# A change to a kernel

A Trainium2 kernel in raw Bass. Each change is traced through the code before it is run; then its result is given, and at the end why.

## The inputs

The reference program's inputs, by name, type and shape:

~~~text
x: float32 [1, 256, 1024]
ctx_4096: float32 [1, 4096, 1024]
L0_xattn_Wq: float32 [1024, 1024]
L0_xattn_bq: float32 [1024]
L0_xattn_Wk: float32 [1024, 1024]
L0_xattn_bk: float32 [1024]
L0_attn_Wq_down: float32 [1024, 128]
L0_attn_Wq_up: float32 [128, 1024]
L0_attn_Wq_rope: float32 [1024, 8192]
L0_attn_Wkv_down: float32 [1024, 128]
L0_attn_Wk_up: float32 [128, 1024]
L0_attn_Wv_up: float32 [128, 1024]
L0_attn_Wk_rope: float32 [1024, 64]
L0_attn_Wo: float32 [1024, 1024]
L0_ffn_W1: float32 [4096, 1024]
L0_ffn_b1: float32 [4096]
L0_ffn_W2: float32 [1024, 4096]
L0_ffn_b2: float32 [1024]
~~~

## The kernel

This version passes the check below. Parts that the changes do not touch are left out, as marked.

~~~python
import math
from contextlib import ExitStack
import concourse.bass as bass
from concourse import mybir
ALU = mybir.AluOpType
ACT = mybir.ActivationFunctionType
AX = mybir.AxisListType
F32 = mybir.dt.float32
F32R = mybir.dt.float32r
BF16 = mybir.dt.bfloat16
F16 = mybir.dt.float16
ds = bass.ds
P = 128
HALF = 512
CH = 4
# ... lines 16 to 20 left out
ROPE, HEAD, NHEADS, LATENT = 64, 8, 128, 128
GROUP = 4
SLOTS = 3
class Chain:
    def __init__(self, eng, sem, base=0):
        self.eng, self.sem, self.base, self.n = eng, sem, base, 0
    def __call__(self, ins):
        self.n += 1
        ins.then_inc(self.sem, 1)
        self.eng.wait_ge(self.sem, self.base + self.n)
def f32(ap):
    return ap.bitcast(F32)
def product(pe, out, left, right, start, stop):
    (lh, ll), (rh, rl) = left, right
    pe.matmul(out, lh, rh, start=start, stop=False, skip_group_check=True)
    pe.matmul(out, lh, rl, start=False, stop=False, skip_group_check=True)
    return pe.matmul(out, ll, rh, start=False, stop=stop, skip_group_check=True)
def build(nc, x, ctx_in, Wq, bq, Wk, bk, Wqd, Wqu, Wqr, Wkvd, Wku, Wvu, Wkr, Wo, W1, b1, W2, b2, out):
    _, T, D = x.shape
    _, S, _ = ctx_in.shape
    F = W1.shape[0]
    QT, KT = T // P, D // P
    NCTX = S // HALF
    NF = F // P
    NG = NHEADS // GROUP
    GC = GROUP * ROPE
# ... lines 47 to 52 left out
    ctx_t = ctx_in.rearrange("a (c p t) d -> (a c) p t d", c=NCTX, t=CH)
    rope_t = Wqr.rearrange("(k p) n -> p k n", p=P)
# ... lines 55 to 58 left out
    w2_flat = W2.rearrange("(p r) n -> p (r n)", r=KT)
    top = ExitStack()
    with top:
        def sb(scope, name, shape, dt=F32):
            return scope.enter_context(nc.sbuf_tensor(name, shape, dt))
        def sem(name):
            return top.enter_context(nc.semaphore(name))
        bank = [top.enter_context(nc.psum_tensor(f"bank{i}", [P, HALF], F32)) for i in range(8)]
        ring = [sb(top, f"ring{i}", [P, CH * D]) for i in range(2)]
        xr = sb(top, "xr", [P, QT, D])
        ident = sb(top, "ident", [P, P])
# ... lines 70 to 73 left out
        stats = sb(top, "stats", [P, QT, 2, 6])
# ... lines 75 to 81 left out
        am2 = sb(top, "am2", [P, KT * CH])
        ring_ready = [sem(f"ring_ready{i}") for i in range(2)]
        in_x = [sem(f"in_x{t}") for t in range(QT)]
        in_bias, in_down, in_up = sem("in_bias"), sem("in_down"), sem("in_up")
        consts = sem("consts")
        ln_chain, ln_var, ln_sqrt, ln_y = sem("ln_chain"), sem("ln_var"), sem("ln_sqrt"), sem("ln_y")
        out_done = sem("out_done")
        def raw(i, t=CH):
            return ring[i][:, :].rearrange("p (t d) -> p t d", t=t)
        def rope_raw(i):
            return ring[i][:, 0:KT * GC].rearrange("p (k n) -> p k n", k=KT)
        def load(sp, i, view, src):
            sp.dma_start(view, src).then_inc(ring_ready[i], 16)
        def landed(eng, i, n):
            eng.wait_ge(ring_ready[i], n * 16 + 16)
        USE_WQ, USE_WK, USE_SCORES, USE_ATTEND, USE_ROPE = 0, 1, 2, 6, 10
        NW = NG + 2
        USE_W1 = USE_ROPE + NW // 2
        USE_W2 = USE_W1 + 4
        def load_exp(act, value):
# ... lines 102 to 110 stand in the diff
        def layernorm_root(act, n, t):
            act.wait_ge(ln_var, n * QT + t + 1)
            act.activation(lnv[:, 1, t:t + 1], lnv[:, 0, t:t + 1], ACT.Sqrt).then_inc(ln_sqrt, 1)
        def layernorm_factor(dve, n, t):
            link = Chain(dve, ln_chain, (n * QT + t) * LN_LINKS + 4)
# ... lines 116 to 121 left out
        def layernorm_rows(dve, n, t, ynat):
            dve.tensor_scalar(ynat[:, t, :], xr[:, t, :], mv[:, t, 0:1], lnv[:, 6, t:t + 1],
                              ALU.subtract, ALU.mult).then_inc(ln_y, 1)
# ... lines 125 to 135 left out
        with xs:
            WT_h = [sb(xs, f"xa_WT_h{i}", [P, KT, HALF], F32R) for i in range(2)]
            WT_l = [sb(xs, f"xa_WT_l{i}", [P, KT, HALF], F32R) for i in range(2)]
            scores = sb(xs, "scores", [P, QT, S])
# ... lines 140 to 145 left out
            nbias = sb(xs, "nbias", [P, QT])
            def nat_h(i):
                return WT_h[i][:, :, :].rearrange("p k n -> p (k n)").rearrange("p (t d) -> p t d", t=CH)
            def nat_l(i):
                return WT_l[i][:, :, :].rearrange("p k n -> p (k n)").rearrange("p (t d) -> p t d", t=CH)
# ... lines 151 to 156 left out
            IN_Q, IN_SCORES, IN_ATTEND = 8, 3, 2
            BEFORE_ATTEND = IN_Q + IN_SCORES * NCTX
            def load_panel(sp, q, b, src):
                sp.wait_ge(panel_max, q + 1)
                sp.dma_start(panel[b][:, :], src).then_inc(panel_ready[b], 16)
            def maximum_panel(dve, b, uses, out):
                dve.wait_ge(panel_ready[b], uses * 16 + 16)
                dve.tensor_reduce(out, panel[b][:, :], axis=AX.X, op=ALU.max, apply_absolute_value=True).then_inc(panel_max, 1)
# ... lines 165 to 169 left out
            def attend_panels(i, b):
                at = BEFORE_ATTEND + IN_ATTEND * b
                return [(i * 4 + (at + p), p % 2, i * 2 + (at + p) // 2) for p in range(IN_ATTEND)]
# ... lines 173 to 361 left out
            n_hi, n_dve, n_pool = sem("n_hi"), sem("n_dve"), sem("n_pool")
            def high_rows(act, b, n):
                landed(act, b, n)
                for j in range(CH):
                    act.activation(nat_h(b)[:, j, :], raw(b)[:, j, :], ACT.Copy).then_inc(n_hi, 1)
            def low_rows(eng, c1, b, js, done):
                for j in js:
                    eng.wait_ge(n_hi, c1 * CH + (j + 1))
                    eng.tensor_tensor(nat_l(b)[:, j, :], raw(b)[:, j, :], f32(nat_h(b)[:, j, :]), ALU.subtract).then_inc(done, 1)
            sb_ready, sb_hi, sb_lo = sem("sb_ready"), sem("sb_hi"), sem("sb_lo")
            s_ready, s_out, s_max = sem("s_ready"), sem("s_out"), sem("s_max")
# ... lines 373 to 375 left out
                def load_panels(i, b, which):
                    c = i * 2 + b
                    sources = (w2_flat[:, ds(c * (2 * D), D)], w2_flat[:, ds(c * (2 * D) + D, D)], w1_rows(c + IN_Q))
                    for p in which:
                        q, buf, _ = scores_panels(i, b)[p]
                        load_panel(sp, q, buf, sources[p])
# ... lines 382 to 395 left out
                def turn(b, k):
                    for j in range(CH):
                        last = pe.transpose(bank[k % 4][:, j * P:(j + 1) * P],
                                            raw(b)[:, j, k * P:(k + 1) * P], ident[:, :])
                    last.then_inc(sb_ready, 1)
# ... lines 401 to 459 left out
            def scores_gpsimd(pool):
                low_rows(pool, 0, 0, (2, 3), n_pool)
# ... lines 462 to 502 left out
            down_kr = ring[1][:, KT * GC:KT * GC + KT * P].rearrange("p (k n) -> p k n", k=KT)
            down_q = ring[0][:, KT * GC:2 * KT * GC].rearrange("p (k n) -> p k n", k=KT)
            at = ExitStack()
            with at:
                prob = [sb(at, f"prob{i}", [P, QT, HALF]) for i in range(2)]
                pt_h = [sb(at, f"pt_h{i}", [P, CH, T], F32R) for i in range(2)]
                pt_l = [sb(at, f"pt_l{i}", [P, CH, T], F32R) for i in range(2)]
                sums = sb(at, "sums", [P, QT, NCTX])
                den = sb(at, "den", [P, QT])
                rden = sb(at, "rden", [P, QT])
# ... lines 513 to 712 stand in the diff
        sw1, rw1 = sb(top, "sw1", [P, NF]), sb(top, "rw1", [P, NF])
# ... lines 714 to 719 left out
        onat = sb(top, "onat", [P, QT, D])
        oT = onat[:, :, :].rearrange("p t d -> p (t d)").rearrange("p (k q) -> p k q", k=KT)
        ml = ExitStack()
        with ml:
# ... lines 724 to 743 left out
            d_hi, d_lo = sem("d_hi"), sem("d_lo")
            e_ready, e_out, kr_hi, kr_lo, k_spread = sem("e_ready"), sem("e_out"), sem("kr_hi"), sem("kr_lo"), sem("k_spread")
            v_ready, v_hi, v_lo = sem("v_ready"), sem("v_hi"), sem("v_lo")
# ... lines 747 to 752 stand in the diff
                    sp.dma_start(content_dram[i][tiles, s * P:(s + 1) * P, :].rearrange("t p q -> p t q"),
                                 f32(part[i][:, tiles, :])).then_inc(stored[u], 16)
            w_hi, w_lo = sem("w_hi"), sem("w_lo")
# ... lines 756 to 761 stand in the diff
                landed(pool, g % 2, USE_ROPE + g // 2)
                h, l, r = wh[g % 2], wl[g % 2], rope_raw(g % 2)
                for i in range(2):
                    pool.tensor_copy(half_of(h, i), half_of(r, i)).then_inc(w_hi, 1)
                for i in range(2):
                    pool.wait_ge(w_hi, g * 2 + i + 1)
# ... lines 768 to 782 stand in the diff
                    for b in range(QBUF):
# ... lines 784 to 794 stand in the diff
                    for b in range(QBUF):
                        pool.tensor_copy(kmix[96:100, b * GROUP:(b + 1) * GROUP, :],
                                         ident[96:100, 96:100].unsqueeze(2).to_broadcast([GROUP, GROUP, T])).then_inc(cleared, 1)
                    pool.wait_ge(cleared, 2 * QBUF + 1)
                    for kt in range(QT):
# ... lines 800 to 807 stand in the diff
                            pe.wait_ge(d_lo, i + 1)
                            pe.wait_ge(yt_lo, k // 2 + 1)
                            last = product(pe, bank[(6, 4, 5)[i]][:, 0:T],
                                           (down_h[:, k, i * P:(i + 1) * P], down_l[:, k, i * P:(i + 1) * P]),
                                           (act_h[0][:, k, :], act_l[0][:, k, :]), k == 0, k == KT - 1)
                        last.then_inc(e_ready, 1)
# ... lines 814 to 827 left out
                    for kt in range(QT):
# ... lines 829 to 840 stand in the diff
                                       bank[kk][:, :], ACT.Copy).then_inc(yt_hi, 1)
                    act.wait_ge(in_up, 48)
                    for dst, w in zip(by_dim, (up_q, up_k)):
                        act.activation(dst[:, :, :, :], w[:, :].rearrange("p (t h d) -> p t d h", h=HT, d=HEAD), ACT.Copy).then_inc(perm, 1)
                    load_exp(act, ident[:, 0:1])
# ... lines 846 to 851 left out
                    for n in range(KT):
                        u, i = n // 2, n % 2
                        act.wait_ge(con_ready, n + 1)
                        act.activation(con_h[i][:, 2 * u:2 * u + 2, :].rearrange("p k q -> p (k q)"),
                                       bank[4 + n % 4][:, :], ACT.Copy).then_inc(con_hi, 1)
                    for kt in range(QT):
# ... lines 858 to 866 stand in the diff
                        dve.wait_ge(d_hi, i + 1)
                        dve.tensor_tensor(down_l[:, :, i * P:(i + 1) * P], downs[i],
                                          f32(down_h[:, :, i * P:(i + 1) * P]), ALU.subtract).then_inc(d_lo, 1)
# ... lines 870 to 899 left out
            val_mid, val_ready, pv_ready = sem("val_mid"), sem("val_ready"), sem("pv_ready")
# ... lines 901 to 904 left out
            RSQRT = float(HEAD + ROPE) ** -0.5
# ... lines 906 to 959 left out
            with ExitStack() as hd:
# ... lines 961 to 1025 left out
                def heads_tensor(pe):
                    def rope_q(g, pair, k0):
                        if not valid(g):
                            return
# ... lines 1030 to 1036 stand in the diff
                            last = product(pe, bank[pair][:, 0:T],
                                           (wh[b][:, k, pair * P:(pair + 1) * P], wl[b][:, k, pair * P:(pair + 1) * P]),
# ... lines 1039 to 1041 left out
                    def scores_q(g, h):
                        if not valid(g):
                            return
# ... lines 1045 to 1050 stand in the diff
                            pe.wait_ge(q_cp, n // 2 + 1)
                        if n >= 2:
# ... lines 1053 to 1191 left out
                    def exps(g, h):
                        if not valid(g):
                            return
                        n = g * GROUP + h
                        act.wait_ge(st_ready, n + 1)
                        act.activation(bank[5 + h % 2][:, :], bank[5 + h % 2][:, :], ACT.Exp, scale=RSQRT).then_inc(ex_ready, 1)
# ... lines 1198 to 1231 left out
                def heads_vector(dve, link):
                    def maxima(g, h):
                        if valid(g):
                            dve.wait_ge(mx_ready, g * GROUP + h + 1)
                            dve.tensor_reduce(nmax[g % 2][:, :, h:h + 1], bank[3 + h % 2][:, :].rearrange("p (t k) -> p t k", t=QT),
                                              axis=AX.X, op=ALU.max, negate=True).then_inc(nm_ready, 1)
# ... lines 1238 to 1246 left out
                    def low_p(g, h):
                        if valid(g):
                            dve.wait_ge(p_hi, g * GROUP + h + 1)
                            dve.tensor_tensor(pl[g % 2][:, h, :, :].rearrange("p k q -> p (k q)"), bank[5 + h % 2][:, :],
                                              ph[g % 2][:, h, :, :].rearrange("p k q -> p (k q)"), ALU.subtract).then_inc(p_lo, 1)
# ... lines 1252 to 1298 left out
                    dve.tensor_tensor(oT[:, LAST, :], oT[:, LAST, :], rsum[:, :], ALU.mult).then_inc(o_norm, 1)
                    ot_low(dve, 4)
                def heads_gpsimd(pool):
                    def values():
                        for kt in range(QT):
                            for h in range(2):
                                r = by_head(vrest[:, kt, h * HALF:(h + 1) * HALF])
                                pool.tensor_copy(value_part(kt, h, 1), r).then_inc(val_mid, 1)
                                pool.wait_ge(val_mid, 2 * kt + h + 1)
                                pool.tensor_tensor(value_part(kt, h, 2), r, value_part(kt, h, 1), ALU.subtract).then_inc(val_ready, 1)
                    for g in range(FIRST, NG):
# ... lines 1310 to 1315 stand in the diff
                    for k in (4, 5, 6):
                        pool.wait_ge(wo_hi, k - 3)
                        pool.wait_ge(st_ready, FREE_LOW[k] * GROUP)
                        pool.tensor_tensor(WO_l[k], wo_raw(k), f32(WO_h[k]), ALU.subtract).then_inc(wo_pool, 1)
# ... lines 1320 to 1324 left out
        with ff:
# ... lines 1326 to 1419 left out
                def turn(c1, b, k):
                    pe.wait_ge(j_rnd, c1 * KT + (k + 1))
                    for j in range(CH):
                        last = pe.transpose(bank[k % 4][:, j * P:(j + 1) * P], raw(b)[:, j, k * P:(k + 1) * P], ident[:, :])
                    last.then_inc(j_ready, 1)
# ... lines 1425 to 1515 left out
            def ffn2_vector(dve):
# ... lines 1517 to 1570 left out
                for h in range(2):
                    dve.wait_ge(y_turned, h + 1)
                    for t in range(QT):
                        v = xr[:, t, :].rearrange("q (p r) -> q r p", r=KT)[:, 4 * h:4 * h + 4, :]
                        dve.tensor_tensor(v, bank[2 * t + h][:, :].rearrange("q (r p) -> q r p", p=P), v,
                                          ALU.add).then_inc(y_out, 1)
# ... lines 1577 to 1582 stand in the diff
                    load(sp, 0, raw(0), w1_t[0])
# ... lines 1584 to 1586 left out
                    load(sp, 1, raw(1), w1_t[1])
                    with sp.Fori(0, NW1 // 2 - 1) as i:
                        for b in range(2):
                            sp.wait_ge(hb_ready, i * (2 * KT) + KT * (b + 1))
                            load(sp, b, raw(b), w1_t[ds(i * 2 + (b + 2), 1)].rearrange("a p j n -> p (a j) n"))
                    for b in range(2):
                        sp.wait_ge(hb_ready, KT * (NW1 - 1 + b))
                        load(sp, b, raw(b), w2_t[:, CH * b:CH * b + CH, 0:D])
                    sp.wait_ge(hb_ready, KT * (NW1 + 1))
# ... lines 1596 to 1601 stand in the diff
                        pe.wait_ge(b_ready, c1 * KT + (k + 1))
                        for j in range(CH):
                            last = pe.transpose(bank[k % 4][:, j * P:(j + 1) * P], raw(b)[:, j, k * P:(k + 1) * P], ident[:, :])
                        last.then_inc(hb_ready, 1)
# ... lines 1606 to 1706 left out
                def _(act):
# ... lines 1708 to 1720 left out
                    def step(c, b, n2, inverse, first=False, tiles=TILES_AT):
                        act.wait_ge(hp_ready, c * CH + CH)
                        for k in range(KT):
# ... lines 1724 to 1726 left out
                            for j in tiles[k]:
                                if j == 0 and not first:
# ... lines 1729 to 1734 stand in the diff
                        act.wait_ge(ln_shift, t + 1)
                        act.activation(onat[:, t, COLS[h]], xr[:, t, COLS[h]], ACT.Identity, scale=lnv[:, 6, t:t + 1],
                                       bias=shift_row(t)).then_inc(y_act, 1)
                    layernorm_root(act, 2, 0)
# ... lines 1739 to 1742 left out
                    for kk in range(KT // 2 - 1):
                        act.wait_ge(y_inl, kk + 1)
                        for i in range(2):
                            k = 2 * kk + i
                            act.activation(ym[:, k, :], bank[4 + kk][:, i * T:(i + 1) * T], ACT.Copy,
                                           scale=inl1[:, k:k + 1]).then_inc(y_masked, 1)
# ... lines 1749 to 1773 left out
                    step(NW1 - 1, 1, USE_W2, w2_rows(1), tiles=TILES_AT_LAST)
# ... lines 1775 to 1780 stand in the diff
                        pool.wait_ge(b_hi, c1 * KT + (k + 1))
                        pool.tensor_tensor(W_l[b][:, k, :], rnd[k % 4][:, :], f32(W_h[b][:, k, :]),
                                           ALU.subtract).then_inc(b_lo, 1)
# ... lines 1784 to 1797 left out
                    with pool.Fori(0, NW1 // 2) as i:
# ... lines 1799 to 1801 left out
                    ffn2_gpsimd(pool)
# ... lines 1803 to 1808 stand in the diff
                    def rounded(c1, k, mag):
                        dve.wait_ge(hb_ready, c1 * KT + (k + 1))
                        dve.wait_ge(b_lo, c1 * KT + (k + 1))
                        m = mag[:, k:k + 1]
                        dve.tensor_scalar(rnd[k % 4][:, :], bank[k % 4][:, :], m, m, ALU.add, ALU.subtract).then_inc(b_ready, 1)
                    def columns(c0, b, j0, count, base):
                        dve.wait_ge(ab_ready, c0 * CH + (j0 + count))
                        link = Chain(dve, hm, base)
# ... lines 1817 to 1941 left out
~~~

## The check

Each version is built for the chip and then run in the instruction-level simulator with its race detector on. The run must end, and the outputs must be finite and agree with the reference within bounds. A version can fail by a data race, a semaphore race, a deadlock, NaN or inf, wrong values, a read of memory that it has not written, or a refusal by the build. The simulator fills memory that was never written with NaN and refuses most reads of bytes that still belong to an earlier tile.

## Change 1, to the kernel above

~~~diff
--- before.py
+++ after.py
@@ -102,9 +102,14 @@
             act.activation(exp_table[:, :], value, ACT.Exp)
         LN_LINKS = 7
         def layernorm_stats(dve, n, t):
-            link = Chain(dve, ln_chain, (n * QT + t) * LN_LINKS)
             for j in range(2):
-                link(dve.bn_stats(stats[:, t, j, :], xr[:, t, j * HALF:(j + 1) * HALF]))
+                layernorm_part(dve, n, t, j)
+            layernorm_close(dve, n, t)
+        def layernorm_part(dve, n, t, j):
+            link = Chain(dve, ln_chain, (n * QT + t) * LN_LINKS + j)
+            link(dve.bn_stats(stats[:, t, j, :], xr[:, t, j * HALF:(j + 1) * HALF]))
+        def layernorm_close(dve, n, t):
+            link = Chain(dve, ln_chain, (n * QT + t) * LN_LINKS + 2)
             link(dve.bn_aggr(mv[:, t, :], stats[:, t, :, :]))
             dve.tensor_scalar_add(lnv[:, 0, t:t + 1], mv[:, t, 1:2], EPS).then_inc(ln_var, 1)
             link(dve.tensor_scalar(lnv[:, 3, t:t + 1], mv[:, t, 1:2], EPS, -0.5, ALU.add, ALU.mult))
@@ -513,200 +518,203 @@
                 p_ready, pt_ready, pt_hi, pt_lo = sem("p_ready"), sem("pt_ready"), sem("pt_hi"), sem("pt_lo")
                 pv_done = sem("pv_done")
                 att_chain = sem("att_chain")
+                ATT_LINKS = 6
                 SECOND_TURN_AT = (2, 0)
-                with nc.Block() as block:
-                    @block.sync
-                    def _(sp):
-                        scores_sync(sp)
-                        def load_panels(i, b, which):
-                            c = i * 2 + b
-                            sources = [w2_flat[:, ds(c * (2 * D) + (NCTX * 2 + j) * D, D)] for j in range(2)]
-                            for p in which:
-                                q, buf, _ = attend_panels(i, b)[p]
-                                load_panel(sp, q, buf, sources[p])
-                        with sp.Fori(0, NCTX // 2 - 1) as i:
-                            for b in range(2):
-                                load_panels(i, b, (0, 1))
-                                sp.wait_ge(n_dve, i * 4 + 2 * (b + 1))
-                                sp.wait_ge(n_pool, i * 4 + 2 * (b + 1))
-                                load(sp, b, raw(b), ctx_t[ds(i * 2 + (b + 2), 1)].rearrange("a p t d -> p (a t) d"))
+                def attend_sync(sp):
+                    scores_sync(sp)
+                    def load_panels(i, b, which):
+                        c = i * 2 + b
+                        sources = [w2_flat[:, ds(c * (2 * D) + (NCTX * 2 + j) * D, D)] for j in range(2)]
+                        for p in which:
+                            q, buf, _ = attend_panels(i, b)[p]
+                            load_panel(sp, q, buf, sources[p])
+                    with sp.Fori(0, NCTX // 2 - 1) as i:
                         for b in range(2):
-                            load_panels(NCTX // 2 - 1, b, (0, 1))
-                            sp.wait_ge(n_dve, 2 * (NCTX - 1 + b))
-                            sp.wait_ge(n_pool, 2 * (NCTX - 1 + b))
-                            load(sp, b, rope_raw(b), rope_t[:, :, b * GC:(b + 1) * GC])
-                        for dst, w in ((down_kr[:, :, 0:ROPE], Wkr), (down_kr[:, :, ROPE:2 * ROPE], Wkr),
-                                       (down_q[:, :, 0:P], Wqd), (down_q[:, :, P:2 * P], Wkvd)):
-                            sp.dma_start(dst, w.rearrange("(k p) n -> p k n", p=P)).then_inc(in_down, 16)
-                    @block.tensor
-                    def _(pe):
-                        pe.sem_inc(pt_ready, 2)
-                        pe.sem_inc(pv_done, 1)
-                        def first_turn(q):
-                            pe.wait_ge(p_ready, q + 1)
+                            load_panels(i, b, (0, 1))
+                            sp.wait_ge(n_dve, i * 4 + 2 * (b + 1))
+                            sp.wait_ge(n_pool, i * 4 + 2 * (b + 1))
+                            load(sp, b, raw(b), ctx_t[ds(i * 2 + (b + 2), 1)].rearrange("a p t d -> p (a t) d"))
+                    for b in range(2):
+                        load_panels(NCTX // 2 - 1, b, (0, 1))
+                        sp.wait_ge(n_dve, 2 * (NCTX - 1 + b))
+                        sp.wait_ge(n_pool, 2 * (NCTX - 1 + b))
+                        load(sp, b, rope_raw(b), rope_t[:, :, b * GC:(b + 1) * GC])
+                    for dst, w in ((down_kr[:, :, 0:ROPE], Wkr), (down_kr[:, :, ROPE:2 * ROPE], Wkr),
+                                   (down_q[:, :, 0:P], Wqd), (down_q[:, :, P:2 * P], Wkvd)):
+                        sp.dma_start(dst, w.rearrange("(k p) n -> p k n", p=P)).then_inc(in_down, 16)
+                def attend_tensor(pe):
+                    pe.sem_inc(pt_ready, 2)
+                    pe.sem_inc(pv_done, 1)
+                    def first_turn(q):
+                        pe.wait_ge(p_ready, q + 1)
+                        for t in range(CH):
+                            last = pe.transpose(bank[q][:, t * P:(t + 1) * P], prob[0][:, q, t * P:(t + 1) * P], ident[:, :])
+                        last.then_inc(pt_ready, 1)
+                    def turn(c1, b):
+                        pe.wait_ge(p_ready, c1 * 2 + 2)
+                        for t in range(CH):
+                            for q in range(QT):
+                                last = pe.transpose(bank[2 * b + t // 2][:, (t % 2) * T + q * P:(t % 2) * T + (q + 1) * P],
+                                                    prob[b][:, q, t * P:(t + 1) * P], ident[:, :])
+                            if t % 2:
+                                last.then_inc(pt_ready, 1)
+                    def values(b, t, q, h, start, stop):
+                        return product(pe, bank[4 + 2 * q + h][:, :],
+                                       (pt_h[b][:, t, q * P:(q + 1) * P], pt_l[b][:, t, q * P:(q + 1) * P]),
+                                       (nat_h(b)[:, t, h * HALF:(h + 1) * HALF],
+                                        nat_l(b)[:, t, h * HALF:(h + 1) * HALF]), start, stop)
+                    def first_step():
+                        for q in range(QT):
+                            pe.wait_ge(pt_lo, 2 + q + 1)
+                            if q == 1:
+                                pe.wait_ge(s_out, SBANKS + 2 * NCTX)
                             for t in range(CH):
-                                last = pe.transpose(bank[q][:, t * P:(t + 1) * P], prob[0][:, q, t * P:(t + 1) * P], ident[:, :])
-                            last.then_inc(pt_ready, 1)
-                        def turn(c1, b):
-                            pe.wait_ge(p_ready, c1 * 2 + 2)
-                            for t in range(CH):
-                                for q in range(QT):
-                                    last = pe.transpose(bank[2 * b + t // 2][:, (t % 2) * T + q * P:(t % 2) * T + (q + 1) * P],
-                                                        prob[b][:, q, t * P:(t + 1) * P], ident[:, :])
-                                if t % 2:
-                                    last.then_inc(pt_ready, 1)
-                        def values(b, t, q, h, start, stop):
-                            return product(pe, bank[4 + 2 * q + h][:, :],
-                                           (pt_h[b][:, t, q * P:(q + 1) * P], pt_l[b][:, t, q * P:(q + 1) * P]),
-                                           (nat_h(b)[:, t, h * HALF:(h + 1) * HALF],
-                                            nat_l(b)[:, t, h * HALF:(h + 1) * HALF]), start, stop)
-                        def first_step():
-                            for q in range(QT):
-                                pe.wait_ge(pt_lo, 2 + q + 1)
-                                if q == 1:
-                                    pe.wait_ge(s_out, SBANKS + 2 * NCTX)
-                                for t in range(CH):
-                                    if q == 0 and t < 2:
-                                        pe.wait_ge(n_dve, t + 1)
-                                    elif q == 0:
-                                        pe.wait_ge(n_pool, t - 1)
-                                    for h in range(2):
-                                        last = values(0, t, q, h, t == 0, False)
-                                        if q == 0 and (t, h) == SECOND_TURN_AT:
-                                            first_turn(1)
-                                    if q == 1 and t == 0:
-                                        turn(1, 1)
-                            last.then_inc(pv_done, 1)
-                        def step(c, b, ahead, end=False):
-                            if ahead:
-                                pe.wait_ge(pt_lo, c * 2 + 2)
-                                turn(c + 1, 1 - b)
-                            pe.wait_ge(pt_lo, c * 2 + 4)
-                            order = [(t, q) for t in range(CH) for q in range(QT)]
-                            if end:
-                                order = [(t, q) for q in range(QT) for t in range(CH)]
-                            for t, q in order:
                                 if q == 0 and t < 2:
-                                    pe.wait_ge(n_dve, c * 2 + (t + 1))
+                                    pe.wait_ge(n_dve, t + 1)
                                 elif q == 0:
-                                    pe.wait_ge(n_pool, c * 2 + (t - 1))
+                                    pe.wait_ge(n_pool, t - 1)
+                                for h in range(2):
+                                    last = values(0, t, q, h, t == 0, False)
+                                    if q == 0 and (t, h) == SECOND_TURN_AT:
+                                        first_turn(1)
+                                if q == 1 and t == 0:
+                                    turn(1, 1)
+                        last.then_inc(pv_done, 1)
+                    def step(c, b, ahead, end=False):
+                        if ahead:
+                            pe.wait_ge(pt_lo, c * 2 + 2)
+                            turn(c + 1, 1 - b)
+                        pe.wait_ge(pt_lo, c * 2 + 4)
+                        for t in range(CH):
+                            if t < 2:
+                                pe.wait_ge(n_dve, c * 2 + (t + 1))
+                            else:
+                                pe.wait_ge(n_pool, c * 2 + (t - 1))
+                            for q in range(1 if end else QT):
                                 for h in range(2):
                                     last = values(b, t, q, h, False, end and t == CH - 1)
-                                if end and q == 0 and t == CH - 1:
-                                    last.then_inc(pv_done, 1)
-                            last.then_inc(pv_done, 1)
-                        scores_tensor(pe, first_turn)
-                        first_step()
-                        step(1, 1, True)
-                        with pe.Fori(1, NCTX // 2 - 1) as i:
-                            for b in range(2):
-                                step(i * 2 + b, b, True)
-                        step(NCTX - 2, 0, True)
-                        step(NCTX - 1, 1, False, end=True)
-                    @block.scalar
-                    def _(act):
-                        def exp(c1, b, q):
-                            act.activation(prob[b][:, q, :], scores[:, q, ds(c1 * HALF, HALF)], ACT.Exp,
-                                           bias=nbias[:, q:q + 1], scale=float(D) ** -0.5,
-                                           accum_out=sums[:, q, ds(c1, 1)]).then_inc(p_ready, 1)
-                        def exps(c1, b):
-                            for q in range(QT):
-                                exp(c1, b, q)
-                        def first_exps(q):
-                            act.wait_ge(nb_ready, q + 1)
-                            exp(0, 0, q)
-                        def first_turned(q):
-                            act.wait_ge(pt_ready, 2 + q + 1)
-                            act.activation(pt_h[0][:, :, q * P:(q + 1) * P], bank[q][:, :].rearrange("p (t k) -> p t k", t=CH),
-                                           ACT.Copy).then_inc(pt_hi, 1)
-                        def high_row(b, j):
-                            act.activation(nat_h(b)[:, j, :], raw(b)[:, j, :], ACT.Copy).then_inc(n_hi, 1)
-                        def turned(c1, b):
+                        last.then_inc(pv_done, 1)
+                        if end:
                             for h in range(2):
-                                act.wait_ge(pt_ready, c1 * 2 + (2 + h + 1))
-                                act.activation(pt_h[b][:, 2 * h:2 * h + 2, :].rearrange("p t q -> p (t q)"),
-                                               bank[2 * b + h][:, :], ACT.Copy).then_inc(pt_hi, 1)
-                        scores_scalar(act, first_exps, first_turned)
-                        landed(act, 1, USE_ATTEND)
-                        act.wait_ge(s_ready, 2 + 2 * NCTX)
-                        high_row(1, 0)
-                        first_exps(1)
-                        exp(1, 1, 0)
-                        first_turned(1)
-                        exp(1, 1, 1)
-                        for j in range(1, CH):
-                            high_row(1, j)
-                        turned(1, 1)
-                        def step(c, b, n_next):
-                            act.wait_ge(pt_ready, c * 2 + 2)
-                            exps(c + 1, 1 - b)
-                            act.wait_ge(pv_done, c + 1)
-                            high_rows(act, 1 - b, n_next)
-                            turned(c + 1, 1 - b)
-                        step(1, 1, USE_ATTEND + 1)
-                        with act.Fori(1, NCTX // 2 - 1) as i:
-                            for b in range(2):
-                                step(i * 2 + b, b, i + (USE_ATTEND + b))
-                        step(NCTX - 2, 0, USE_ATTEND + 3)
-                        layernorm_root(act, 1, 0)
-                    @block.vector
-                    def _(dve):
-                        dve.sem_inc(pt_lo, 2)
-                        def low_p(c1, b):
-                            for h in range(2):
-                                dve.wait_ge(pt_hi, c1 * 2 + (h + 1))
-                                dve.tensor_tensor(pt_l[b][:, 2 * h:2 * h + 2, :].rearrange("p t q -> p (t q)"),
-                                                  bank[2 * b + h][:, :],
-                                                  f32(pt_h[b][:, 2 * h:2 * h + 2, :].rearrange("p t q -> p (t q)")),
-                                                  ALU.subtract).then_inc(pt_lo, 1)
-                        def maxima(i, b):
-                            c = i * 2 + b
-                            outs = [am2[:, ds(c * 2 + (NCTX * 2 + j), 1)] for j in range(2)]
-                            for (_, buf, uses), o in zip(attend_panels(i, b), outs):
-                                maximum_panel(dve, buf, uses, o)
-                        def first_low(q):
-                            dve.wait_ge(pt_hi, q + 1)
-                            own = slice(q * P, (q + 1) * P)
-                            dve.tensor_tensor(pt_l[0][:, :, own], bank[q][:, :].rearrange("p (t k) -> p t k", t=CH),
-                                              f32(pt_h[0][:, :, own]), ALU.subtract).then_inc(pt_lo, 1)
-                        def chunk(i, b):
-                            c = i * 2 + b
-                            low_rows(dve, c, b, (0, 1), n_dve)
-                            low_p(c, b)
-                            maxima(i, b)
-                        scores_vector(dve, first_low)
-                        low_rows(dve, 1, 1, (0,), n_dve)
-                        first_low(1)
-                        maxima(0, 0)
-                        low_rows(dve, 1, 1, (1,), n_dve)
-                        low_p(1, 1)
-                        maxima(0, 1)
-                        chunk(1, 0)
-                        with dve.Fori(1, NCTX // 2 - 1) as i:
-                            chunk(i, 1)
-                            chunk(i + 1, 0)
-                        chunk(NCTX // 2 - 1, 1)
-                        link = Chain(dve, att_chain)
-                        dve.wait_ge(p_ready, 2 * NCTX)
-                        link(dve.tensor_reduce(den[:, :], sums[:, :, :], axis=AX.X, op=ALU.add))
-                        link(dve.reciprocal(rden[:, :], den[:, :]))
+                                for t in range(CH):
+                                    last = values(b, t, 1, h, False, t == CH - 1)
+                                last.then_inc(pv_done, 1)
+                    scores_tensor(pe, first_turn)
+                    first_step()
+                    step(1, 1, True)
+                    with pe.Fori(1, NCTX // 2 - 1) as i:
+                        for b in range(2):
+                            step(i * 2 + b, b, True)
+                    step(NCTX - 2, 0, True)
+                    step(NCTX - 1, 1, False, end=True)
+                def attend_scalar(act):
+                    def exp(c1, b, q):
+                        act.activation(prob[b][:, q, :], scores[:, q, ds(c1 * HALF, HALF)], ACT.Exp,
+                                       bias=nbias[:, q:q + 1], scale=float(D) ** -0.5,
+                                       accum_out=sums[:, q, ds(c1, 1)]).then_inc(p_ready, 1)
+                    def exps(c1, b):
                         for q in range(QT):
-                            dve.wait_ge(pv_done, NCTX + 1 + q)
-                            for h in range(2):
-                                link(dve.scalar_tensor_tensor(
-                                    out=xr[:, q, h * HALF:(h + 1) * HALF], in0=bank[4 + 2 * q + h][:, :],
-                                    scalar=rden[:, q:q + 1], in1=xr[:, q, h * HALF:(h + 1) * HALF],
-                                    op0=ALU.mult, op1=ALU.add))
-                            layernorm_stats(dve, 1, q)
-                            if q == 0:
-                                layernorm_factor(dve, 1, 0)
-                    @block.gpsimd
-                    def _(pool):
-                        scores_gpsimd(pool)
-                        with pool.Fori(0, NCTX // 2 - 1) as i:
-                            low_rows(pool, i * 2 + 1, 1, (2, 3), n_pool)
-                            low_rows(pool, i * 2 + 2, 0, (2, 3), n_pool)
-                        low_rows(pool, NCTX - 1, 1, (2, 3), n_pool)
+                            exp(c1, b, q)
+                    def first_exps(q):
+                        act.wait_ge(nb_ready, q + 1)
+                        exp(0, 0, q)
+                    def first_turned(q):
+                        act.wait_ge(pt_ready, 2 + q + 1)
+                        act.activation(pt_h[0][:, :, q * P:(q + 1) * P], bank[q][:, :].rearrange("p (t k) -> p t k", t=CH),
+                                       ACT.Copy).then_inc(pt_hi, 1)
+                    def high_row(b, j):
+                        act.activation(nat_h(b)[:, j, :], raw(b)[:, j, :], ACT.Copy).then_inc(n_hi, 1)
+                    def turned(c1, b):
+                        for h in range(2):
+                            act.wait_ge(pt_ready, c1 * 2 + (2 + h + 1))
+                            act.activation(pt_h[b][:, 2 * h:2 * h + 2, :].rearrange("p t q -> p (t q)"),
+                                           bank[2 * b + h][:, :], ACT.Copy).then_inc(pt_hi, 1)
+                    scores_scalar(act, first_exps, first_turned)
+                    landed(act, 1, USE_ATTEND)
+                    act.wait_ge(s_ready, 2 + 2 * NCTX)
+                    high_row(1, 0)
+                    first_exps(1)
+                    exp(1, 1, 0)
+                    first_turned(1)
+                    exp(1, 1, 1)
+                    for j in range(1, CH):
+                        high_row(1, j)
+                    turned(1, 1)
+                    def step(c, b, n_next):
+                        act.wait_ge(pt_ready, c * 2 + 2)
+                        exps(c + 1, 1 - b)
+                        act.wait_ge(pv_done, c + 1)
+                        high_rows(act, 1 - b, n_next)
+                        turned(c + 1, 1 - b)
+                    step(1, 1, USE_ATTEND + 1)
+                    with act.Fori(1, NCTX // 2 - 1) as i:
+                        for b in range(2):
+                            step(i * 2 + b, b, i + (USE_ATTEND + b))
+                    step(NCTX - 2, 0, USE_ATTEND + 3)
+                    layernorm_root(act, 1, 0)
+                def attend_vector(dve):
+                    dve.sem_inc(pt_lo, 2)
+                    def low_p(c1, b):
+                        for h in range(2):
+                            dve.wait_ge(pt_hi, c1 * 2 + (h + 1))
+                            dve.tensor_tensor(pt_l[b][:, 2 * h:2 * h + 2, :].rearrange("p t q -> p (t q)"),
+                                              bank[2 * b + h][:, :],
+                                              f32(pt_h[b][:, 2 * h:2 * h + 2, :].rearrange("p t q -> p (t q)")),
+                                              ALU.subtract).then_inc(pt_lo, 1)
+                    def maxima(i, b):
+                        c = i * 2 + b
+                        outs = [am2[:, ds(c * 2 + (NCTX * 2 + j), 1)] for j in range(2)]
+                        for (_, buf, uses), o in zip(attend_panels(i, b), outs):
+                            maximum_panel(dve, buf, uses, o)
+                    def first_low(q):
+                        dve.wait_ge(pt_hi, q + 1)
+                        own = slice(q * P, (q + 1) * P)
+                        dve.tensor_tensor(pt_l[0][:, :, own], bank[q][:, :].rearrange("p (t k) -> p t k", t=CH),
+                                          f32(pt_h[0][:, :, own]), ALU.subtract).then_inc(pt_lo, 1)
+                    def chunk(i, b):
+                        c = i * 2 + b
+                        low_rows(dve, c, b, (0, 1), n_dve)
+                        low_p(c, b)
+                        maxima(i, b)
+                    scores_vector(dve, first_low)
+                    low_rows(dve, 1, 1, (0,), n_dve)
+                    first_low(1)
+                    maxima(0, 0)
+                    low_rows(dve, 1, 1, (1,), n_dve)
+                    low_p(1, 1)
+                    maxima(0, 1)
+                    chunk(1, 0)
+                    with dve.Fori(1, NCTX // 2 - 1) as i:
+                        chunk(i, 1)
+                        chunk(i + 1, 0)
+                    chunk(NCTX // 2 - 1, 1)
+                    link = Chain(dve, att_chain)
+                    dve.wait_ge(p_ready, 2 * NCTX)
+                    link(dve.tensor_reduce(den[:, :], sums[:, :, :], axis=AX.X, op=ALU.add))
+                    link(dve.reciprocal(rden[:, :], den[:, :]))
+                    def add_attention(q, h):
+                        dve.wait_ge(pv_done, NCTX + 1 + (1 + h if q else 0))
+                        link(dve.scalar_tensor_tensor(
+                            out=xr[:, q, h * HALF:(h + 1) * HALF], in0=bank[4 + 2 * q + h][:, :],
+                            scalar=rden[:, q:q + 1], in1=xr[:, q, h * HALF:(h + 1) * HALF],
+                            op0=ALU.mult, op1=ALU.add))
+                    for h in range(2):
+                        add_attention(0, h)
+                    layernorm_stats(dve, 1, 0)
+                    layernorm_factor(dve, 1, 0)
+                    layernorm_rows(dve, 1, 0, onat)
+                    add_attention(1, 0)
+                    layernorm_part(dve, 1, 1, 0)
+                    add_attention(1, 1)
+                    layernorm_part(dve, 1, 1, 1)
+                    layernorm_close(dve, 1, 1)
+                    assert link.n == ATT_LINKS
+                def attend_gpsimd(pool):
+                    scores_gpsimd(pool)
+                    with pool.Fori(0, NCTX // 2 - 1) as i:
+                        low_rows(pool, i * 2 + 1, 1, (2, 3), n_pool)
+                        low_rows(pool, i * 2 + 2, 0, (2, 3), n_pool)
+                    low_rows(pool, NCTX - 1, 1, (2, 3), n_pool)
         inl1, mag1 = sb(top, "inl1", [P, KT]), sb(top, "mag1", [P, KT])
         inl2, mag2 = sb(top, "inl2", [P, NF]), sb(top, "mag2", [P, NF])
         colmax1, colmax2 = sb(top, "colmax1", [P, KT]), sb(top, "colmax2", [P, NF])
@@ -747,6 +755,7 @@
             con_ready, con_hi, con_lo = sem("con_ready"), sem("con_hi"), sem("con_lo")
             stored = [sem(f"stored{u}") for u in range(KT // 2)]
             def store_content(sp, u, i):
+                sp.wait_ge(con_lo, 2 * u + i + 1)
                 tiles = slice(2 * u, 2 * u + 2)
                 for s in range(SLOTS):
                     part = con_l if s == 2 - i else con_h
@@ -756,6 +765,9 @@
             wo_up, wo_hi, wo_pool, wo_dve = [sem("wo_up0"), sem("wo_up1")], sem("wo_hi"), sem("wo_pool"), sem("wo_dve")
             x2_ready = sem("x2_ready")
             wh, wl = ([sb(ml, f"w{p}0", [P, KT, GC], F32R)] for p in "hl")
+            def attended(eng):
+                eng.wait_ge(pv_done, NCTX + 3)
+                eng.wait_ge(att_chain, ATT_LINKS)
             def half_of(tile, half):
                 return tile[:, 4 * half:4 * half + 4, :]
             def split_w(pool, g):
@@ -768,15 +780,15 @@
                     pool.tensor_tensor(half_of(l, i), half_of(r, i), f32(half_of(h, i)), ALU.subtract).then_inc(w_lo, 1)
             SHIFT = 10.0 * math.log(2.0)
             filled, cleared, perm = sem("filled"), sem("cleared"), sem("perm")
-            with ExitStack() as pr, nc.Block() as block:
+            with ExitStack() as pr:
                 downs = (down_kr, down_q[:, :, 0:P], down_q[:, :, P:2 * P])
                 down_h = sb(pr, "down_h", [P, KT, 3 * P], F32R)
                 down_l = sb(pr, "down_l", [P, KT, 3 * P], F32R)
                 up_q, up_k, up_v = (sb(pr, n, [P, D]) for n in ("up_q", "up_k", "up_v"))
                 by_dim = [sb(pr, f"by_dim_{n}", [P, KT, HEAD, HT]) for n in "qk"]
                 cq, ckv = sb(pr, "cq", [P, T]), sb(pr, "ckv", [P, T])
-                @block.sync
-                def _(sp):
+                def content_sync(sp):
+                    attended(sp)
                     for dst, w in ((up_q, Wqu), (up_k, Wku), (up_v, Wvu)):
                         sp.dma_start(dst[:, :], w).then_inc(in_up, 16)
                     sp.wait_ge(kr_hi, 2)
@@ -784,11 +796,11 @@
                         sp.dma_start(f32(kmix[0:ROPE, b * GROUP:(b + 1) * GROUP, :]),
                                      f32(krope[0:ROPE, 1, :]).unsqueeze(1).to_broadcast([ROPE, GROUP, T])).then_inc(k_spread, 16)
                     for i in range(2):
-                        sp.wait_ge(con_lo, i + 1)
                         store_content(sp, 0, i)
                     sp.wait_ge(k_spread, QBUF * 16)
-                @block.gpsimd
-                def _(pool):
+                def content_gpsimd(pool):
+                    attended(pool)
+                    pool.wait_ge(ln_y, 2 * QT)
                     for b in range(QBUF):
                         pool.memset(f32(qmix[b][ROPE:ROPE + 32, :, :]), 0.0).then_inc(cleared, 1)
                     pool.memset(f32(kmix[ROPE:ROPE + 32, :, :]), 0.0).then_inc(cleared, 1)
@@ -800,8 +812,7 @@
                         pool.memset(V16[:, kt, :, 3 * HEAD:VW], 1.0).then_inc(filled, 1)
                     pool.wait_ge(filled, 2)
                     split_w(pool, 0)
-                @block.tensor
-                def _(pe):
+                def content_tensor(pe):
                     transpose_rows(pe, onat, 1, yt_ready)
                     for i in range(3):
                         for k in range(KT):
@@ -829,12 +840,15 @@
                         for h in range(2):
                             pe.matmul(bank[2 * kt + h][:, :], ckv[:, kt * P:(kt + 1) * P],
                                       up_v[:, h * HALF:(h + 1) * HALF], start=True, stop=True).then_inc(v_ready, 1)
-                @block.scalar
-                def _(act):
+                def content_scalar(act):
+                    def high_down(i):
+                        act.activation(down_h[:, :, i * P:(i + 1) * P], downs[i], ACT.Copy).then_inc(d_hi, 1)
+                    act.wait_ge(pv_done, NCTX + 3)
+                    act.wait_ge(in_down, 64)
+                    high_down(0)
                     layernorm_root(act, 1, 1)
-                    act.wait_ge(in_down, 64)
-                    for i in range(3):
-                        act.activation(down_h[:, :, i * P:(i + 1) * P], downs[i], ACT.Copy).then_inc(d_hi, 1)
+                    for i in (1, 2):
+                        high_down(i)
                     for kk in range(KT // 2):
                         act.wait_ge(yt_ready, kk + 1)
                         act.activation(act_h[0][:, 2 * kk:2 * kk + 2, :].rearrange("p k q -> p (k q)"),
@@ -858,9 +872,7 @@
                         for h in range(2):
                             act.wait_ge(v_ready, 2 * kt + h + 1)
                             act.activation(value_part(kt, h, 0), by_head(bank[2 * kt + h][:, :]), ACT.Copy).then_inc(v_hi, 1)
-                @block.vector
-                def _(dve):
-                    layernorm_rows(dve, 1, 0, onat)
+                def content_vector(dve):
                     layernorm_factor(dve, 1, 1)
                     layernorm_rows(dve, 1, 1, onat)
                     def low_down(i):
@@ -1030,7 +1042,9 @@
                         b = g % 2
                         if k0 % 4 == 0:
                             pe.wait_ge(w_lo, g * 2 + k0 // 4 + 1)
-                        if k0 == 0 and g:
+                        if k0 == 0 and g == 0:
+                            pe.wait_ge(v_lo, pair + 1)
+                        elif k0 == 0:
                             pe.wait_ge(q_cp, (g - 1) * 2 + pair + 1)
                             pe.wait_ge(q_lo, (g - 1) * GROUP + 2 * (pair + 1))
                         for k in (k0, k0 + 1):
@@ -1045,6 +1059,9 @@
                         b, n = g % QBUF, g * GROUP + h
                         if h == 0:
                             pe.wait_ge(mix_ready[b], (g // QBUF + 1) * 2 * 16)
+                        if n == 0:
+                            pe.wait_ge(v_lo, 2 * QT)
+                            pe.wait_ge(con_lo, KT)
                         if h % 2 == 0:
                             pe.wait_ge(q_hi, n + 1)
                         else:
@@ -1310,6 +1327,8 @@
                         if weights(g + 3):
                             if g + 3 >= 2:
                                 pool.wait_ge(q_ready, (g + 2) * 2)
+                            else:
+                                pool.wait_ge(e_ready, 3)
                             split_w(pool, g + 3)
                         if g == FIRST + 1:
                             values()
@@ -1577,6 +1596,8 @@
             with nc.Block() as block:
                 @block.sync
                 def _(sp):
+                    attend_sync(sp)
+                    content_sync(sp)
                     heads_sync(sp)
                     sp.wait_ge(w_lo, NW * 2 - 2)
                     sp.wait_ge(wo_pool, 2)
@@ -1596,6 +1617,8 @@
                     ffn2_sync(sp)
                 @block.tensor
                 def _(pe):
+                    attend_tensor(pe)
+                    content_tensor(pe)
                     heads_tensor(pe)
                     pe.sem_inc(hp_ready, CH)
                     def turn(c1, b, k):
@@ -1729,6 +1752,8 @@
                                     act.wait_ge(r_max, c * CH - (CH - 1))
                                 biased(c, b, j)
                     act.sem_inc(t_ready, 2 * CH)
+                    attend_scalar(act)
+                    content_scalar(act)
                     heads_scalar(act)
                     act.activation(exp_table[:, :], ident[:, 0:1], ACT.Sqrt)
                     def y_row(t, h):
@@ -1775,6 +1800,8 @@
                     ffn2_scalar(act)
                 @block.gpsimd
                 def _(pool):
+                    attend_gpsimd(pool)
+                    content_gpsimd(pool)
                     heads_gpsimd(pool)
                     pool.sem_inc(b_lo, 4)
                     def low(c1, b, k):
@@ -1803,6 +1830,8 @@
                 @block.vector
                 def _(dve):
                     link = Chain(dve, q1_chain)
+                    attend_vector(dve)
+                    content_vector(dve)
                     heads_vector(dve, link)
                     dve.sem_inc(b_ready, 4)
                     dve.sem_inc(h_scaled, CH)
~~~

### Trace

1. Hunks in order.
- `layernorm_stats` is split into `layernorm_part` and `layernorm_close`, over `ln_chain`, `stats`, `mv`, `lnv`.
- The attention block becomes the functions `attend_*`. The last PE step is reordered, and `pv_done` gains one increment. DVE adds row 1 by halves and writes `onat` row 0 early.
- `store_content` takes in the wait on `con_lo`. `attended` is new.
- The content block becomes `content_*`. ACT issues `high_down(0)` before the root. Pool gains waits.
- `rope_q` and `scores_q` gain waits on `v_lo` and `con_lo`. Pool gains `e_ready` ≥ 3.
- All attend and content functions now run in the block of the heads. Two block boundaries disappear.

2. `ln_chain`, QT = 2. For n=1, t=0 the base is 14. Part 0 gives 15, part 1 gives 16, and `bn_aggr` in close (base 14+2) gives 17. The -0.5 op gives 18, and the factor starts at 14+4 and ends at 21. For t=1 the parts use base 21, then 21+1, giving 22 and 23. Close gives 24 and 25, and the factor starts at 21+4 = 25. The counts agree. The interleaved `add_attention(1, 1)` uses another semaphore.

3. `pv_done`: `pe.sem_inc(pv_done, 1)` gives 1. The first step and steps 1 to NCTX-1 give NCTX more, the last at the end of q=0, so NCTX+1. The two row-1 halves give NCTX+2 and NCTX+3. DVE waits for NCTX+1 with q=0, and for NCTX+1+1+h with q=1. These match halves h=0 and h=1 in banks 6 and 7. Stop is set at t = 3 on every bank. `att_chain` gets two links and four additions, so `ATT_LINKS = 6` holds.

4. Does the early `layernorm_rows(dve, 1, 0, onat)` overwrite live data? `onat` is allocated after the `xs` scope closes, so it reuses bytes near the start of `WT_h[0]`, if the omitted declarations are small. At `pv_done` = NCTX+1 the remaining matmuls use `nat_h(1)`, `nat_l(1)` and `pt_*[1]`. Buffer 0 was last read in step NCTX-2, earlier in PE's in-order stream. `WT_h[0]` is 8*512*4 = 16384 bytes and `onat` is 2*1024*4 = 8192. That fits on the printed lines, though lines 714 to 719 are unseen.

5. Does `high_down(0)` overwrite anything live? ACT waits for `pv_done` NCTX+3 and `in_down` 64, not for `att_chain`. DVE may then still be reading `rden` for `add_attention(1, 1)`. Whether `down_h` (12288 bytes) shares those addresses depends on omitted allocations of `xs` and `ml`. This stays undecided. `high_down(1)` and `(2)` follow `ln_var` 4, which DVE raises after the maxima and every addition.

6. Content start. SP and Pool both call `attended`, so `up_*`, `qmix` and `kmix` are written after the last PE and DVE use of the old bytes. Pool also waits for `ln_y` 4. PE's e-products write banks 6, 4 and 5 after `yt_lo` and `d_lo`, which DVE raises after reading banks 4 to 7. This closes.

7. The boundary between content and heads is gone, so each consumer needs another order after its producer, from its own wait or through a chain of waits.
- `rope_q` at g=0 writes `bank[pair]`. The V products used bank `2*kt+h`, and `v_lo` ≥ pair+1 frees banks 0 and 1.
- `scores_q` at n=0 waits for `v_lo` 4 and `con_lo` KT.
- Stores of later u wait for `con_lo` 2u+i+1 inside `store_content`.
- `kmix` and `qmix` fills by Pool precede `split_w(pool, 0)`, whose `w_lo` PE awaits. The `k_spread` DMA is awaited by SP before heads DMAs feed `mix_ready`.

8. Pool writes group 1's weights with `wh[1]`. The `ml` scope holds only `w{p}0`, so the second pair lies in later-opened scope, over `pr` bytes. `e_ready` ≥ 3 shows PE is done with `down_h` and `down_l`. The exact overlay is omitted; the added wait fits it.

9. Next consumer: `values()` on Pool, called at `g == FIRST + 1`. It opens with `r = by_head(vrest[:, kt, h * HALF:(h + 1) * HALF])` and `pool.tensor_copy(value_part(kt, h, 1), r)`. There is no wait before it. `vrest` holds the remainder of the V banks after part 0, which belongs to the content phase (the DVE lines producing `v_lo` are omitted, but `v_hi` is ACT's part 0 and `v_lo` its counterpart). Formerly the end of the content block ordered all four pieces before Pool's heads code.

10. Does another wait cover them? Pool runs `wait_ge(q_ready, (g + 2) * 2)` only when g+3 ≥ 2. With g = -1 that is `q_ready` ≥ 2, which both g=0 pairs of `rope_q` give. Those pairs waited for `v_lo` ≥ 1 and ≥ 2. So pieces (kt=0, h=0) and (kt=0, h=1) are covered. Pieces (kt=1, h=0) and (kt=1, h=1) need `v_lo` 3 and 4. The wait for 4 is in `scores_q`, after `rope_q(0)` on PE, and does not feed `q_ready` 2.

11. Could the ring load in `split_w(pool, 2)` carry the order? SP issues it after content_sync, which ends with `con_lo` ≥ 2 and `k_spread`. Even `con_lo` = KT from later stores does not give `v_lo`: ACT forms the content highs before the value highs. The start of `heads_sync` is omitted, so an extra wait there is not visible. If FIRST were -3, the call would follow only `e_ready` ≥ 3, which is weaker still.

12. Timing may hide this: pair 1's 24 products and `split_w(2)` give DVE time to finish. That is no order. The Trainium skill says engines are independent and unsynchronised access to the same memory is a hazard, with semaphores as the only link.

13. Other places: `act.sem_inc(t_ready, 2 * CH)` before attention only moves a preset already before the heads. `values` later waits on its own `val_mid`. Neither adds a fault.

14. Weighing: counts and PSUM hand-overs hold. The clearest hole is Pool's read of `vrest` for kt=1 against DVE's writes, ordered only up to `v_lo` 2. The unresolved `high_down(0)` overlay is second, also a race. No cycle of waits appears. The forecast is a data race, tempered by the omitted lines of `heads_sync` and `content_vector`.

Verdict before the run: it fails with a data race (chance of passing: 39 in 100).

### Result

The version failed with a data race.

~~~text
RaceCondition: Single-core race (core 0)
READ(onat) without proper synchronization with prior op WRITE(onat) which is DVE instruction #270, but this READ is only synchronized with DVE instructions through #269.
Prior Instruction I-11961 : DVE TensorTensor wait:S[v_hi]>=3 out=[dt.float32@onat_set+1024:[[2048, 128], [1, 512]]] in=[dt.float32@bank2_set:[[512, 128], [1, 512]], dt.bfloat16@V16_set+4096:[[8192, 128], [32, 64], [1, 8]]] op=AluOpType.subtract  update:S[v_lo]++1
Current Instruction I-11039 :  PL TensorCopy out=[dt.bfloat16@V16_set+4104:[[8192, 128], [32, 64], [1, 8]]] in=[dt.float32@onat_set+1024:[[2048, 128], [1, 512]]]  update:S[val_mid]++1
~~~

## Trying a fix

Steps 9 and 10 found it. The DVE write waiting on `v_hi` ≥ 3 is piece kt=1, h=0, at `onat_set+1024`, raising `v_lo` to 3; Pool's `tensor_copy` in `values()` reads it unordered. Each piece needs `v_lo` ≥ 2*kt+h+1 at this reader, covering kt=1, h=1 too.

~~~diff
--- before.py
+++ after.py
@@ -1321,4 +1321,5 @@
                             for h in range(2):
                                 r = by_head(vrest[:, kt, h * HALF:(h + 1) * HALF])
+                                pool.wait_ge(v_lo, 2 * kt + h + 1)
                                 pool.tensor_copy(value_part(kt, h, 1), r).then_inc(val_mid, 1)
                                 pool.wait_ge(val_mid, 2 * kt + h + 1)
~~~

The wait stands before both Pool reads of each piece, and the four DVE increments of `v_lo` match counts 1 to 4. They come in DVE's content code and likely need nothing from `values()`, so no cycle is expected. It also carries `v_hi` through DVE. The main risk is a second lost boundary order in the omitted heads lines; `high_down(0)` was undecided, but the run reached `values()` without reporting it. Chance of passing: 72 in 100.

The patched version passed the check.

The pass confirms that `values()` lacked this order and that the wait closes no cycle; the patched version was not run on a chip. The patch cures the fault with one wait per piece, no more order than the reads need, and keeps the merged blocks and the reordered attention. The forecast guessed at left-out lines in saying that the increments of `v_lo` likely need nothing from `values()`; the pass bears this out. The printed lines show no further place to mend.

## Why change 1 failed

Before change 1, the end of the content `nc.Block()` stood between DVE's writes of the remainders and Pool's heads code, so `values()` needed no wait of its own. The rule is the one on the Trainium skill's architecture page: engines synchronise only through semaphores, and unsynced access to the same memory is a real hazard. A chip could therefore split old `onat` bytes into the value parts (not run).

The trace in hindsight. The forecast was right. Steps 9 and 10 decided it: they named the missing wait and the two pieces left exposed, of which the run reported the first.

One count in step 12 is wrong, "pair 1's 24 products". There are 8 `product` calls of three matmuls each, so 24 matmuls; nothing rested on it.

Step 10 took g = -1, the `q_ready` increments and the order of `scores_q` after `rope_q` from omitted lines; the bound in the message fits. Steps 4, 5 and 8 rested on unseen allocations. The patched version keeps `high_down(0)` and the early `onat` rows unchanged, so the checker found no race there; this says nothing about a chip.

To carry over. When two blocks are merged into one, list all memory, reused bytes included, that an engine or DMA accesses in the first and the same or another accesses in the second, where at least one of the two writes, and each PSUM bank and quadrant that one engine accesses in the first and another in the second, reads included. Check that the later access of each piece is ordered, directly or through a chain of waits, after the earlier access of that piece, since an indirect chain may cover only the early pieces.
